# A change to a kernel

A Trainium2 kernel in Tile for eight cores. Each change is traced through the code before it is run; then its result is given, and at the end why.

## The inputs

From the reference program:

~~~python
kernel_name = 'mk_recurrent_d1_jaxref_r4_e9a0b2'
~~~

The reference program's inputs, by name, type and shape, before any split over the cores:

~~~text
L0_attn_x: bfloat16 [4, 1024, 256]
L0_attn_W_in: bfloat16 [8, 1024, 256]
L0_attn_conv_w: bfloat16 [8, 512, 4]
L0_attn_conv_b: bfloat16 [8, 512]
L0_attn_W_x: bfloat16 [8, 48, 512]
L0_attn_W_dt: bfloat16 [8, 512, 16]
L0_attn_b_dt: bfloat16 [8, 512]
L0_attn_A_log: bfloat16 [8, 512, 16]
L0_attn_D_par: bfloat16 [8, 512]
L0_attn_W_out: bfloat16 [8, 256, 512]
L0_ffn_Wr: bfloat16 [256, 8]
L0_ffn_W1: bfloat16 [8, 256, 1024]
L0_ffn_b1: bfloat16 [8, 1024]
L0_ffn_W2: bfloat16 [8, 1024, 256]
L0_ffn_b2: bfloat16 [8, 256]
~~~

## The kernel

This version passes the check below.

~~~python
from collections import deque
from contextlib import ExitStack
from concourse import mybir, bass
from concourse.libnrt import get_dma_mask_from_physical, logical_to_physical_core_id, PhysicalAddress
from concourse.masks import make_identity
BF = mybir.dt.bfloat16
F = mybir.dt.float32
ACT = mybir.ActivationFunctionType
OP = mybir.AluOpType
POOL = mybir.EngineType.Pool
DEPTH, T, TC, NCH = 8, 1024, 512, 2
NS = 16
FMAX = 3.4028234663852886e38
LIM = 1048576.0
XLIM = 1e24
MANUAL = {mybir.EngineType.Activation, mybir.EngineType.PE}
def input_shard_spec():
    row = ("core_a", "core_b")
    return {
        "L0_attn_x": (row, None, None),
        "L0_attn_conv_w": (None, "hbm", None),
        "L0_attn_conv_b": (None, "hbm"),
        "L0_attn_W_dt": (None, "hbm", None),
        "L0_attn_b_dt": (None, "hbm"),
        "L0_attn_A_log": (None, "hbm", None),
        "L0_attn_D_par": (None, "hbm"),
    }
def kernel(tc, ins, outs):
    nc = tc.nc
    V, S, G, PE, SY = nc.vector, nc.scalar, nc.gpsimd, nc.tensor, nc.sync
    I = {k[3:]: v for k, v in ins.items()}
    I = {k.replace("attn_", "").replace("ffn_", ""): v for k, v in I.items()}
    out = outs[0]
    hs = SY.partition_id() % 2
    hv = V.partition_id() % 2
    with ExitStack() as st:
        cst = st.enter_context(tc.sbuf_pool(name="cst", bufs=1))
        dram = st.enter_context(tc.tile_pool(name="dr", bufs=1, space=bass.MemoryType.DRAM))
        ps = st.enter_context(tc.psum_pool(name="ps", bufs=2))
        psb = st.enter_context(tc.psum_pool(name="psb", bufs=4))
        psy = st.enter_context(tc.psum_pool(name="psy", bufs=1))
        def cl_tile(shape, dt, name):
            return ps.tile(shape, dt, name=name, tag="cl")
        idb = cst.tile([128, 128], BF, name="idb")
        make_identity(nc, idb[:])
        idf = cst.tile([128, 128], F, name="idf")
        make_identity(nc, idf[:])
        onec = cst.tile([128, 1], BF, name="onec")
        V.memset(onec[:], 1.0)
        ones = cst.tile([1, 128], BF, name="ones")
        V.memset(ones[:], 1.0)
        pown = cst.tile([1, NCH, TC], F, name="pown")
        ppar = cst.tile([1, NCH, TC], F, name="ppar")
        x32 = cst.tile([128, 2, T], F, name="x32")
        xb = cst.tile([128, 2, 3 + T], BF, name="xb")
        xto = cst.tile([128, 4, 256], BF, name="xto")
        gate = cst.tile([128, 4, 256], BF, name="gate")
        acc = cst.tile([128, 4, 256], F, name="acc")
        xob = cst.tile([128, 2, 4, 128], BF, name="xob")
        oh = cst.tile([128, 4, 8], F, name="oh")
        b1c = cst.tile([128, 8, 8], F, name="b1c")
        ur = cst.tile([128, NCH, 2, TC], BF, name="ur")
        yr = cst.tile([128, NCH, 2, TC], BF, name="yr")
        dB_d = [dram.tile([128 * 8193], BF, name=f"dB_d{i}") for i in range(2)]
        C_d = [dram.tile([16, TC], BF, name=f"C_d{i}") for i in range(2)]
        every = dram.tile([128, NCH, 8, 512], BF, name="every")
        def full(d, r):
            return d[0:128 * r].rearrange("(k r) -> k r", r=r)
        def diag(d, r):
            return d[:].rearrange("(k r) -> k r", r=r + 1)[:, 0:r].rearrange("k (n m) -> k n m", m=128)[:, :, 0]
        rt = st.enter_context(tc.sbuf_pool(name="rt", bufs=1))
        wt = st.enter_context(tc.sbuf_pool(name="wt", bufs=2))
        w1p = st.enter_context(tc.sbuf_pool(name="w1p", bufs=1))
        cc = st.enter_context(tc.collective(replica_groups=[list(range(8))], shared_outs=[ur[:], yr[:], every[:], ppar[:]], sems=8))
        def exchange(dst, src, sem):
            for arm in tc.SwitchCoreId([POOL], n=128):
                pd = logical_to_physical_core_id(arm.logical ^ 1, 0, trn_type="TRN2")
                mask = get_dma_mask_from_physical(arm.pa.phys, pd)
                pa = PhysicalAddress.from_phys(pd)
                cc.remote_dma(dst, src, remote_sem=sem, pid=pa.pnc, routing_id=pa.rid, dma_engine_mask=mask)
            cc.wait_inc(sem, bin(mask).count("1"), acquire=[dst])
        def prep_load(l):
            wi = w1p.tile([128, 4, 256], BF, name="wi")
            for j in range(2):
                SY.dma_start(wi[:, j, :], I["W_in"][l, bass.ds(hs * 256 + j * 128, 128), :])
                SY.dma_start(wi[:, 2 + j, :], I["W_in"][l, bass.ds(hs * 256 + 512 + j * 128, 128), :])
            cw = w1p.tile([128, 2, 4], BF, name="cw")
            SY.dma_start(cw[:], I["conv_w"][l].rearrange("(b p) r -> p b r", p=128))
            al = w1p.tile([128, 2, 16], BF, name="al")
            SY.dma_start(al[:], I["A_log"][l].rearrange("(b p) r -> p b r", p=128))
            vec = w1p.tile([128, 3, 2], BF, name="vec")
            for j, nm in enumerate(("conv_b", "b_dt", "D_par")):
                SY.dma_start(vec[:, j, :], I[nm][l].rearrange("(b p) -> p b", p=128))
            wd = w1p.tile([128, 2, 16], BF, name="wd")
            SY.dma_start(wd[:], I["W_dt"][l].rearrange("(b p) r -> p b r", p=128))
            wo = w1p.tile([128, 2, 2, 256], BF, name="wo")
            wx = w1p.tile([48, 2, 256], BF, name="wx")
            for s in range(2):
                off = hs * 256 if s == 0 else hs * (-256) + 256
                SY.dma_start(wx[:, s, :], I["W_x"][l, :, bass.ds(off, 256)])
                for db in range(2):
                    SY.dma_start(wo[:, db, s, :], I["W_out"][l, db * 128:(db + 1) * 128, bass.ds(off, 256)])
            return wi, cw, al, vec, wd, wo, wx
        def prep(l, W, loads):
            wi, cw, al, vec, wd, wo, wx = loads
            bias = wt.tile([128, 2, 2], F, name="bias")
            V.tensor_copy(bias[:], vec[:, 0:2, :])
            W["bias"] = bias
            dcw = w1p.tile([128, 8, 128], BF, name="dcw")
            for b in range(2):
                G.tensor_tensor(dcw[:, 4 * b:4 * b + 4], idb[:].unsqueeze(1).to_broadcast([128, 4, 128]), cw[:, b, :].unsqueeze(2).to_broadcast([128, 4, 128]), OP.mult)
            A = wt.tile([128, 2, NS], F, name="A")
            S.activation(A[:], al[:], ACT.Exp)
            V.tensor_scalar(A[:], A[:], -1.0, None, OP.mult)
            W["A"] = A
            dD = wt.tile([128, 2, 128], BF, name="dD")
            G.tensor_tensor(dD[:], idb[:].unsqueeze(1).to_broadcast([128, 2, 128]), vec[:, 2, :].unsqueeze(2).to_broadcast([128, 2, 128]), OP.mult)
            W["dD"] = dD
            yield 1
            wxt = wt.tile([128, 4, 49], BF, name="wxt")
            V.memset(wxt[:, :, 48:49], 1.0)
            p = cl_tile([128, 4, 48], BF, "p_wx")
            for q in range(4):
                PE.transpose(p[:, q, :], wx[:, q // 2, (q % 2) * 128:(q % 2 + 1) * 128], idb[0:48, 0:48])
            S.activation(wxt[:, :, 0:48], p[:], ACT.Copy)
            W["wxt"] = wxt
            yield 1
            wdt = wt.tile([16, 2, 128], BF, name="wdt")
            p = cl_tile([16, 2, 128], BF, "p_wd")
            for cb in range(2):
                PE.transpose(p[:, cb, :], wd[:, cb, :], idb[:])
            S.activation(wdt[:], p[:], ACT.Copy)
            W["wdt"] = wdt
            yield 1
            wz = wt.tile([128, 2, 2, 128], BF, name="wz")
            p = cl_tile([128, 2, 2, 128], BF, "p_wz")
            for db in range(2):
                for cb in range(2):
                    PE.transpose(p[:, db, cb, :], wi[:, 2 + cb, db * 128:(db + 1) * 128], idb[:])
            S.activation(wz[:], p[:], ACT.Copy)
            W["wz"] = wz
            yield 1
            wk = wt.tile([128, 2, 2, 4, 128], BF, name="wk")
            for db in range(2):
                for cb in range(2):
                    p = cl_tile([128, 4, 128], F, "p_wk")
                    for k in range(4):
                        PE.matmul(p[:, k, :], wi[:, cb, db * 128:(db + 1) * 128], dcw[:, cb * 4 + k, :], start=True, stop=True)
                    S.activation(wk[:, db, cb], p[:], ACT.Copy)
                    yield 1
            W["wk"] = wk
            wot = wt.tile([128, 4, 2, 128], BF, name="wot")
            p = cl_tile([128, 4, 2, 128], BF, "p_wo")
            for q in range(4):
                for db in range(2):
                    PE.transpose(p[:, q, db, :], wo[:, db, q // 2, (q % 2) * 128:(q % 2 + 1) * 128], idb[:])
                if q == 1:
                    yield 1
            S.activation(wot[:], p[:], ACT.Copy)
            W["wot"] = wot
            yield 1
        def router():
            xo32 = rt.tile([128, 2, 4, 128], F, name="xo32")
            for db in range(2):
                V.tensor_copy(xo32[:, db].rearrange("p (c b) k -> p c (b k)", b=2), x32[:, db, :].rearrange("p (c h k) -> p c h k", h=2, k=256)[:, :, bass.ds(hv, 1), :].squeeze(2))
            G.tensor_copy(xob[:], xo32[:])
            wr32 = rt.tile([128, 2, 8], F, name="wr32")
            V.tensor_copy(wr32[:], wr[:])
            pl = cl_tile([128, 4, 8], F, "pl")
            for c in range(4):
                for db in range(2):
                    PE.matmul(pl[:, c, :], xo32[:, db, c, :], wr32[:, db, :], start=(db == 0), stop=(db == 1))
            lg = rt.tile([128, 4, 8], F, name="lg")
            V.tensor_copy(lg[:], pl[:])
            mx = rt.tile([128, 4], F, name="mx")
            V.reduce_max(mx[:], lg[:], axis=mybir.AxisListType.X)
            mxb = mx[:].unsqueeze(2).to_broadcast([128, 4, 8])
            yield 1
            sh = rt.tile([128, 4, 8], F, name="sh")
            V.tensor_tensor(sh[:], lg[:], mxb, OP.subtract)
            S.activation(sh[:], sh[:], ACT.Exp)
            sm = rt.tile([128, 4], F, name="sm")
            V.reduce_sum(sm[:], sh[:], axis=mybir.AxisListType.X)
            pm = rt.tile([128, 4], F, name="pm")
            V.reciprocal(pm[:], sm[:])
            rank = rt.tile([128, 4, 8], F, name="rank")
            for e in range(8):
                V.memset(rank[:, :, e], float(8 - e))
            V.tensor_tensor(oh[:], lg[:], mxb, OP.is_ge)
            V.tensor_tensor(oh[:], oh[:], rank[:], OP.mult)
            V.reduce_max(mx[:], oh[:], axis=mybir.AxisListType.X)
            V.tensor_tensor(oh[:], oh[:], mxb, OP.is_equal)
            V.tensor_tensor(oh[:], oh[:], pm[:].unsqueeze(2).to_broadcast([128, 4, 8]), OP.mult)
            yield 1
            pb = cl_tile([128, 8, 8], BF, "pb")
            for fb in range(8):
                PE.transpose(pb[:, fb, :], b1r[:, fb * 128:(fb + 1) * 128], idb[0:8, 0:8])
            V.tensor_copy(b1c[:], pb[:])
            yield 1
        with ExitStack() as s1:
            p1 = s1.enter_context(tc.sbuf_pool(name="p1", bufs=1))
            xt = p1.tile([128, 8, 256], BF, name="xt")
            for q in range(2):
                SY.dma_start(xt[:, 4 * q:4 * q + 4, :], I["x"][0].rearrange("(t p) d -> p t d", p=128)[:, 4 * q:4 * q + 4, :])
            loads0 = prep_load(0)
            wr = rt.tile([128, 2, 8], BF, name="wr")
            SY.dma_start(wr[:], I["Wr"][:, :].rearrange("(b p) e -> p b e", p=128))
            b1r = rt.tile([8, 1024], BF, name="b1r")
            SY.dma_start(b1r[:], I["b1"][:, :])
            z = p1.tile([128, 4096], BF, name="zeros")
            G.memset(z[:], 0.0)
            for d in dB_d:
                for hh in range(2):
                    SY.dma_start(full(d, 8192)[:, hh * 4096:(hh + 1) * 4096], z[:])
            st6 = p1.tile([128, 8, 6], F, name="st6")
            mv = p1.tile([128, 8, 2], F, name="mv")
            for t in range(8):
                V.bn_stats(st6[:, t, :], xt[:, t, :])
                V.bn_aggr(mv[:, t, :], st6[:, t, :])
            rstd = p1.tile([128, 8], F, name="rstd")
            V.tensor_scalar(rstd[:], mv[:, :, 1], 1e-5, None, OP.add)
            S.activation(rstd[:], rstd[:], ACT.Ln)
            S.activation(rstd[:], rstd[:], ACT.Exp, scale=-0.5)
            xn = p1.tile([128, 8, 256], F, name="xn")
            for t in range(8):
                V.tensor_scalar(xn[:, t, :], xt[:, t, :], mv[:, t, 0:1], rstd[:, t:t + 1], OP.subtract, OP.mult)
            V.memset(xb[:, :, 0:3], 0.0)
            for q in range(2):
                for db in range(2):
                    pt = cl_tile([128, 512], F, "pt")
                    for j in range(4):
                        PE.transpose(pt[:, j * 128:(j + 1) * 128], xn[:, 4 * q + j, db * 128:(db + 1) * 128], idf[:])
                    S.activation(xb[:, db, 3 + q * 512:3 + (q + 1) * 512], pt[:], ACT.Copy)
                    V.tensor_copy(x32[:, db, q * 512:(q + 1) * 512], pt[:])
            V.tensor_copy(xto[:].rearrange("p (c b) d -> p c b d", b=2), xt[:].rearrange("p (c h b) d -> p c h b d", h=2, b=2)[:, :, bass.ds(hv, 1), :, :].squeeze(2))
            Ws = {0: {}}
            for _ in prep(0, Ws[0], loads0):
                pass
        apool = st.enter_context(tc.sbuf_pool(name="apool", bufs=7))
        hpool = st.enter_context(tc.sbuf_pool(name="hpool", bufs=5))
        ctp = st.enter_context(tc.sbuf_pool(name="ctp", bufs=5))
        qp = st.enter_context(tc.sbuf_pool(name="qp", bufs=3))
        cl = st.enter_context(tc.sbuf_pool(name="cl", bufs=2))
        c1 = st.enter_context(tc.sbuf_pool(name="c1", bufs=1))
        def pre(l, c, W, R):
            i = l * NCH + c
            t0 = c * TC
            R["W"] = W
            u = cl.tile([128, 2, TC], BF, name="u")
            px = [cl_tile([128, TC], F, f"px{cb}") for cb in range(2)]
            for cb in range(2):
                for k in range(4):
                    for db in range(2):
                        PE.matmul(px[cb][:], W["wk"][:, db, cb, k, :], xb[:, db, t0 + k:t0 + k + TC], start=(k == 0 and db == 0), stop=(k == 3 and db == 1))
                    if k == 1 or (k == 3 and cb == 0):
                        yield 1
            for cb in range(2):
                S.activation(u[:, cb], px[cb][:], ACT.Silu, bias=W["bias"][:, 0, cb:cb + 1])
            V.tensor_scalar(u[:], u[:], LIM, None, OP.min)
            exchange(ur[:, c], u[:], cc.sems[c])
            R["u"] = u
            hold[0] = 1
            yield 1
            zs = cl.tile([128, 2, TC], BF, name="zs")
            pz = [cl_tile([128, TC], F, f"pz{cb}") for cb in range(2)]
            for cb in range(2):
                for db in range(2):
                    PE.matmul(pz[cb][:], W["wz"][:, db, cb, :], xb[:, db, 3 + t0:3 + t0 + TC], start=(db == 0), stop=(db == 1))
                if cb == 0:
                    yield 1
            for cb in range(2):
                S.activation(zs[:, cb], pz[cb][:], ACT.Silu)
            hold[0] = 0
            R["zs"] = zs
            yield 4
            us = [u[:, 0, :], u[:, 1, :], ur[:, c, 0, :], ur[:, c, 1, :]]
            pd = cl_tile([49, TC], F, "pd")
            for q in range(4):
                PE.matmul(pd[:], W["wxt"][:, q, :], us[q], start=(q == 0), stop=(q == 3))
            xd = c1.tile([49, TC], BF, name="xd")
            V.tensor_scalar(xd[:], pd[:], LIM, -LIM, OP.min, OP.max)
            cd, dd = C_d[i % 2], dB_d[i % 2]
            SY.dma_start(cd[:], xd[32:48, :])
            pbt = cl_tile([128, 4, NS], F, "pbt")
            for kb in range(4):
                for q in range(4):
                    PE.matmul(pbt[:, kb, :], us[q][:, kb * 128:(kb + 1) * 128], W["wxt"][:, q, 16:32], start=(q == 0), stop=(q == 3))
                if kb == 1:
                    yield 1
            bt = c1.tile([128, 4, NS], BF, name="bt")
            V.tensor_scalar(bt[:], pbt[:], LIM, -LIM, OP.min, OP.max)
            SY.dma_start(diag(dd, 8192), bt[:].rearrange("p b n -> p (b n)"))
            dB0 = qp.tile([128, 4, 4, 128], BF, name="dB")
            V.tensor_tensor(dB0[:], idb[:].unsqueeze(1).unsqueeze(1).to_broadcast([128, 4, 4, 128]), bt[:, :, 0:4].unsqueeze(3).to_broadcast([128, 4, 4, 128]), OP.mult)
            yield 1
            dl = cl.tile([128, 2, TC], BF, name="dl")
            pdt = [cl_tile([128, TC], F, f"pdt{cb}") for cb in range(2)]
            for cb in range(2):
                PE.matmul(pdt[cb][:], W["wdt"][:, cb, :], xd[0:16, :], start=True, stop=True)
            for cb in range(2):
                S.activation(dl[:, cb], pdt[cb][:], ACT.Softplus, bias=W["bias"][:, 1, cb:cb + 1])
            R["dB"] = [dB0]
            R["cb"] = []
            for q in range(4):
                if q > 0:
                    dB = qp.tile([128, 4, 4, 128], BF, name="dB")
                    SY.dma_start(dB[:], full(dd, 8192).rearrange("p (b n m) -> p b n m", n=16, m=128)[:, :, 4 * q:4 * q + 4, :])
                    R["dB"].append(dB)
                ct = qp.tile([128, 4, TC], BF, name="cbt")
                SY.dma_start(ct[:], cd[4 * q:4 * q + 4, :].unsqueeze(0).to_broadcast([128, 4, TC]))
                R["cb"].append(ct)
            yield 1
            du = c1.tile([128, 2, TC], BF, name="du")
            V.tensor_tensor(du[:], dl[:], u[:], OP.mult)
            R["dl"] = dl
            yield 1
            pT = cl_tile([128, 2, 4, 128], BF, "pT")
            for cb in range(2):
                for kb in range(4):
                    PE.transpose(pT[:, cb, kb, :], du[:, cb, kb * 128:(kb + 1) * 128], idb[:])
            duT = cl.tile([128, 2, 4, 128], BF, name="duT")
            S.activation(duT[:], pT[:], ACT.Copy)
            R["duT"] = duT
            yield 1
            yield 1
            xa = c1.tile([49, TC], BF, name="xa")
            S.activation(xa[:], xd[:], ACT.Abs)
            pm_ = cl_tile([1, TC], F, "pmass")
            for cb in range(2):
                PE.matmul(pm_[:], onec[:], zs[:, cb, :], start=(cb == 0), stop=False)
            PE.matmul(pm_[:], onec[0:49], xa[:], start=False, stop=True)
            if l == 0:
                S.activation(pown[:, c, :], pm_[:], ACT.Copy)
            else:
                ms = c1.tile([1, TC], F, name="ms")
                S.activation(ms[:], pm_[:], ACT.Copy)
                G.tensor_tensor(pown[:, c, :], pown[:, c, :], ms[:], OP.add)
            if l == DEPTH - 1:
                exchange(ppar[:, c], pown[:, c], cc.sems[6 + c])
            yield 1
        def post(l, c, R):
            W, py = R["W"], R["py"]
            t0 = c * TC
            yg = c1.tile([128, 2, TC], BF, name="yg")
            for cb in range(2):
                V.scalar_tensor_tensor(yg[:, cb], R["zs"][:, cb], LIM, py[:, cb], OP.min, OP.mult)
            exchange(yr[:, c], yg[:], cc.sems[2 + c])
            yield 4
            ys = [yg[:, 0, :], yg[:, 1, :], yr[:, c, 0, :], yr[:, c, 1, :]]
            po = [cl_tile([128, TC], F, f"po{db}") for db in range(2)]
            for db in range(2):
                for q in range(4):
                    PE.matmul(po[db][:], W["wot"][:, q, db, :], ys[q], start=(q == 0), stop=(q == 3))
                V.tensor_tensor(x32[:, db, t0:t0 + TC], po[db][:], x32[:, db, t0:t0 + TC], OP.add)
                if l < DEPTH - 1:
                    V.tensor_scalar(xb[:, db, 3 + t0:3 + t0 + TC], x32[:, db, t0:t0 + TC], XLIM, -XLIM, OP.min, OP.max)
                yield 1 if db == 0 else 2
        def moe_load(e):
            w1 = c1.tile([128, 2, 1024], BF, name="w1")
            w2 = c1.tile([128, 8, 256], BF, name="w2")
            b2 = c1.tile([1, 256], BF, name="b2")
            SY.dma_start(w1[:], I["W1"][e].rearrange("(b p) f -> p b f", p=128))
            SY.dma_start(w2[:], I["W2"][e].rearrange("(b p) f -> p b f", p=128))
            SY.dma_start(b2[:], I["b2"][e:e + 1, :])
            return w1, w2, b2
        def moe(e, loads):
            w1, w2, b2 = loads
            h = c1.tile([128, 8, 512], BF, name="h")
            for fb in range(8):
                ph = cl_tile([128, 512], F, "ph")
                for db in range(2):
                    PE.matmul(ph[:], w1[:, db, fb * 128:(fb + 1) * 128], xob[:, db].rearrange("p c k -> p (c k)"), start=(db == 0), stop=(db == 1))
                S.activation(h[:, fb, :], ph[:], ACT.Gelu, bias=b1c[:, fb, e:e + 1])
                hold[0] = 1 if fb < 7 else 0
                yield 1
            for c in range(4):
                po = cl_tile([128, 256], F, "po")
                for fb in range(8):
                    PE.matmul(po[:], h[:, fb, c * 128:(c + 1) * 128], w2[:, fb, :], start=(fb == 0), stop=False)
                    if fb == 3:
                        yield 1
                PE.matmul(po[:], ones[:], b2[:], start=False, stop=True)
                if e == 0:
                    V.tensor_scalar(acc[:, c, :], po[:], oh[:, c, e:e + 1], None, OP.mult)
                else:
                    V.scalar_tensor_tensor(acc[:, c, :], po[:], oh[:, c, e:e + 1], acc[:, c, :], OP.mult, OP.add)
                yield 1
            if e == 7:
                S.activation(gate[:], acc[:], ACT.Silu)
        def final(c):
            t0 = c * TC
            xf = c1.tile([128, 2, 256], F, name="xf")
            V.tensor_copy(xf[:], x32[:, :, t0:t0 + TC].rearrange("p b (h k) -> p b h k", h=2)[:, :, bass.ds(hv, 1), :].squeeze(2))
            init = 0.0 if c == 0 else pown[:, c - 1, TC - 1:TC]
            V.tensor_tensor_scan(pown[:, c, :], pown[:, c, :], ppar[:, c, :], init, OP.max, OP.max)
            ok = c1.tile([1, 256], BF, name="ok")
            V.tensor_scalar(ok[:].unsqueeze(1), pown[:, c, :].rearrange("p (h k) -> p h k", h=2)[:, bass.ds(hv, 1), :], 0.99 * LIM, None, OP.is_lt)
            pk = cl_tile([128, 2], F, "pk")
            for b in range(2):
                PE.matmul(pk[:, b:b + 1], ok[:, b * 128:(b + 1) * 128], onec[0:1], start=True, stop=True)
            keep = c1.tile([128, 2], F, name="keep")
            V.tensor_copy(keep[:], pk[:])
            yield 1
            pf = cl_tile([128, 2, 256], F, "pf")
            for b in range(2):
                for db in range(2):
                    PE.transpose(pf[:, b, db * 128:(db + 1) * 128], xf[:, db, b * 128:(b + 1) * 128], idf[:])
            s = c1.tile([128, 2, 256], F, name="sfin")
            V.tensor_scalar(s[:], pf[:], FMAX, -FMAX, OP.min, OP.max)
            o = c1.tile([128, 512], BF, name="o")
            for b in range(2):
                V.scalar_tensor_tensor(s[:, b], s[:, b], keep[:, b:b + 1], gate[:, 2 * c + b, :], OP.mult, OP.mult)
            V.tensor_tensor(o[:], s[:].rearrange("p b d -> p (b d)"), xto[:, 2 * c:2 * c + 2, :].rearrange("p b d -> p (b d)"), OP.add)
            inc = cc.remote_dma_broadcast_einops(every[:, c], o[:], remote_sem=cc.sems[4 + c], repeat="R p f -> S p R f")
            cc.wait_inc(cc.sems[4 + c], inc, acquire=[every[:, c]])
            for b in range(4):
                for hh in range(2):
                    (SY if hh == 0 else S).dma_start(out[b, t0 + 256 * hh:t0 + 256 * hh + 256, :].rearrange("(b p) d -> p b d", p=128), every[:, c, 2 * b + hh, :].rearrange("p (b d) -> p b d", b=2))
            yield 1
        hold = [0]
        class Side:
            def __init__(self, *gens):
                self.q, self.wait = deque(gens), 0
            def step(self):
                if self.wait > 0:
                    self.wait -= 1
                    return False
                while self.q:
                    d = next(self.q[0], None)
                    if d is None:
                        self.q.popleft()
                        continue
                    self.wait = d - 1
                    return True
                return False
            def drain(self):
                while self.q:
                    self.wait = 0
                    self.step()
        n = DEPTH * NCH
        LA, LAG, LB, NSTEP = 12, 8, 2, 32
        Rs = {0: {}}
        order = [(q, cb, j) for q in range(4) for cb in range(2) for j in range(4)]
        def emit_exp(i, s):
            R = Rs[i]
            q, cb, j = order[s]
            if j % 2 == 0:
                R.setdefault("a", {})[s // 2] = apool.tile([128, 2, TC], F, name="a")
            S.activation(R["a"][s // 2][:, j % 2, :], R["dl"][:, cb, :], ACT.Exp, scale=R["W"]["A"][:, cb, 4 * q + j:4 * q + j + 1])
        def emit_b(i, s):
            R = Rs[i]
            q, cb, j = order[s]
            bp = psb.tile([128, TC], F, name="bp")
            for kb in range(4):
                PE.matmul(bp[:, kb * 128:(kb + 1) * 128], R["duT"][:, cb, kb, :], R["dB"][q][:, kb, j, :], start=True, stop=True)
            R.setdefault("bs", {})[s] = bp
        def emit_y(i, s):
            R = Rs[i]
            q, cb, j = order[s]
            if s == 0:
                R["py"] = psy.tile([128, 2, TC], F, name="py")
            py = R["py"]
            if q == 0 and j == 0:
                PE.matmul(py[:, cb, :], R["W"]["dD"][:, cb, :], R["u"][:, cb, :], start=True, stop=False)
            PE.matmul(py[:, cb, :], idb[:], R["ct"].pop(s), start=False, stop=(q == 3 and j == 3))
        with tc.manual_schedule(engines=MANUAL):
            Side(pre(0, 0, Ws[0], Rs[0])).drain()
            exp_at, y_q = [0, 0], deque()
            hc = ml = None
            b_at = [0, 0]
            moe_at = {2 * e + 1: e for e in range(7)} | {14: 7}
            def advance_exp(i, s, most):
                while most > 0:
                    ei, es = exp_at
                    if ei >= n or ei * NSTEP + es > i * NSTEP + s + LA or ei not in Rs or "dl" not in Rs[ei]:
                        return
                    emit_exp(ei, es)
                    es += 1
                    exp_at[:] = [ei, es] if es < NSTEP else [ei + 1, 0]
                    most -= 1
            def advance_b(i, s):
                while b_at[0] * NSTEP + b_at[1] <= i * NSTEP + s + LB:
                    bi, bs = b_at
                    if bi >= n or bi not in Rs or "duT" not in Rs[bi]:
                        return
                    emit_b(bi, bs)
                    bs += 1
                    b_at[:] = [bi, bs] if bs < NSTEP else [bi + 1, 0]
            for i in range(n):
                l, c = divmod(i, NCH)
                chain, fill = [], []
                if i > 0:
                    def late(i=i):
                        yield LAG + 1
                        while any(a == i - 1 for a, _ in y_q):
                            yield 1
                        yield from post(*divmod(i - 1, NCH), Rs[i - 1])
                    chain.append(late())
                if i == 0:
                    fill.append(router())
                if c == 0 and l + 1 < DEPTH:
                    Ws[l + 1] = {}
                    fill.append(prep(l + 1, Ws[l + 1], prep_load(l + 1)))
                if i + 1 in moe_at:
                    ml = moe_load(moe_at[i + 1])
                if i in moe_at:
                    fill.append(moe(moe_at[i], mloads))
                mloads = ml
                if i + 1 < n:
                    ln, cn = divmod(i + 1, NCH)
                    Rs[i + 1] = {}
                    chain.append(pre(ln, cn, Ws[ln], Rs[i + 1]))
                if i == n - 1:
                    chain.append(final(0))
                chain, fill = Side(*chain), Side(*fill)
                if c == 0 and l + 1 < DEPTH:
                    fill.wait = 3
                new = cl.tile([128, 2, NS], F, name="hc")
                for s in range(NSTEP):
                    q, cb, j = order[s]
                    if not hold[0]:
                        advance_exp(i, s, 3 if s == 0 and i == 0 else 2)
                    while exp_at[0] < i or exp_at[0] == i and exp_at[1] <= s:
                        advance_exp(i, s, 1)
                    if s == NSTEP - 1:
                        chain.drain()
                        fill.drain()
                    R = Rs[i]
                    advance_b(i, s)
                    if j % 2 == 0:
                        H = hpool.tile([128, 2, TC], BF, name="H")
                    init = 0.0 if c == 0 else hc[:, cb, 4 * q + j:4 * q + j + 1]
                    V.tensor_tensor_scan(H[:, j % 2, :], R["a"][s // 2][:, j % 2, :], R["bs"].pop(s)[:], init, OP.mult, OP.add)
                    if j % 2 == 1:
                        R["a"].pop(s // 2)
                        if c < NCH - 1:
                            G.tensor_copy(new[:, cb, 4 * q + j - 1:4 * q + j + 1], H[:, :, TC - 1])
                        ct = ctp.tile([128, 2, TC], BF, name="ct")
                        G.tensor_tensor(ct[:], H[:], R["cb"][q][:, j - 1:j + 1, :], OP.mult)
                        R.setdefault("ct", {})
                        for k in range(2):
                            R["ct"][s - 1 + k] = ct[:, k, :]
                            y_q.append((i, s - 1 + k))
                    most = 2
                    while y_q and most > 0:
                        yi, ys_ = y_q[0]
                        if i * NSTEP + s - (yi * NSTEP + ys_) < LAG or (ys_ < 4 and yi == i and s < LAG + 3):
                            break
                        y_q.popleft()
                        emit_y(yi, ys_)
                        most -= 1
                    if s < NSTEP - 1:
                        busy = chain.step()
                        if not busy or s % 3 == 0:
                            fill.step()
                hc = new
            while y_q:
                emit_y(*y_q.popleft())
            Side(post(DEPTH - 1, 1, Rs[n - 1]), final(1)).drain()
~~~

## The check

Each version is built for the chip and then run in the instruction-level simulator with its race detector on. The run must end, and the outputs must be finite and agree with the reference within bounds. A version can fail by a data race, a semaphore race, a deadlock, NaN or inf, wrong values, a read of memory that it has not written, or a refusal by the build. The simulator fills memory that was never written with NaN and refuses most reads of bytes that still belong to an earlier tile. Tile gives a tile its slot at its first write; tiles of one tag take their slots in the order in which the code first writes them, while other ready work may be reordered; a deadlock over slots is found when the kernel is built.

## Change 1, to the kernel above

~~~diff
--- before.py
+++ after.py
@@ -237,7 +237,7 @@
             for _ in prep(0, Ws[0], loads0):
                 pass
         apool = st.enter_context(tc.sbuf_pool(name="apool", bufs=7))
-        hpool = st.enter_context(tc.sbuf_pool(name="hpool", bufs=5))
+        hpool = st.enter_context(tc.sbuf_pool(name="hpool", bufs=7))
         ctp = st.enter_context(tc.sbuf_pool(name="ctp", bufs=5))
         qp = st.enter_context(tc.sbuf_pool(name="qp", bufs=3))
         cl = st.enter_context(tc.sbuf_pool(name="cl", bufs=2))
@@ -248,19 +248,19 @@
             R["W"] = W
             u = cl.tile([128, 2, TC], BF, name="u")
             px = [cl_tile([128, TC], F, f"px{cb}") for cb in range(2)]
-            for cb in range(2):
-                for k in range(4):
-                    for db in range(2):
+            for db in range(2):
+                for cb in range(2):
+                    for k in range(4):
                         PE.matmul(px[cb][:], W["wk"][:, db, cb, k, :], xb[:, db, t0 + k:t0 + k + TC], start=(k == 0 and db == 0), stop=(k == 3 and db == 1))
-                    if k == 1 or (k == 3 and cb == 0):
+                    if db == 0 or cb == 0:
                         yield 1
             for cb in range(2):
                 S.activation(u[:, cb], px[cb][:], ACT.Silu, bias=W["bias"][:, 0, cb:cb + 1])
+            R["u"] = u
+            hold[0] = 1
+            yield 1
             V.tensor_scalar(u[:], u[:], LIM, None, OP.min)
             exchange(ur[:, c], u[:], cc.sems[c])
-            R["u"] = u
-            hold[0] = 1
-            yield 1
             zs = cl.tile([128, 2, TC], BF, name="zs")
             pz = [cl_tile([128, TC], F, f"pz{cb}") for cb in range(2)]
             for cb in range(2):
@@ -277,28 +277,28 @@
             pd = cl_tile([49, TC], F, "pd")
             for q in range(4):
                 PE.matmul(pd[:], W["wxt"][:, q, :], us[q], start=(q == 0), stop=(q == 3))
-            xd = c1.tile([49, TC], BF, name="xd")
-            V.tensor_scalar(xd[:], pd[:], LIM, -LIM, OP.min, OP.max)
-            cd, dd = C_d[i % 2], dB_d[i % 2]
-            SY.dma_start(cd[:], xd[32:48, :])
+            xd = cl.tile([49, TC], BF, name="xd")
+            R["xd"] = xd
             pbt = cl_tile([128, 4, NS], F, "pbt")
             for kb in range(4):
                 for q in range(4):
                     PE.matmul(pbt[:, kb, :], us[q][:, kb * 128:(kb + 1) * 128], W["wxt"][:, q, 16:32], start=(q == 0), stop=(q == 3))
                 if kb == 1:
                     yield 1
+            V.tensor_scalar(xd[:], pd[:], LIM, -LIM, OP.min, OP.max)
+            cd, dd = C_d[i % 2], dB_d[i % 2]
+            SY.dma_start(cd[:], xd[32:48, :])
+            yield 1
             bt = c1.tile([128, 4, NS], BF, name="bt")
             V.tensor_scalar(bt[:], pbt[:], LIM, -LIM, OP.min, OP.max)
             SY.dma_start(diag(dd, 8192), bt[:].rearrange("p b n -> p (b n)"))
-            dB0 = qp.tile([128, 4, 4, 128], BF, name="dB")
-            V.tensor_tensor(dB0[:], idb[:].unsqueeze(1).unsqueeze(1).to_broadcast([128, 4, 4, 128]), bt[:, :, 0:4].unsqueeze(3).to_broadcast([128, 4, 4, 128]), OP.mult)
-            yield 1
             dl = cl.tile([128, 2, TC], BF, name="dl")
             pdt = [cl_tile([128, TC], F, f"pdt{cb}") for cb in range(2)]
             for cb in range(2):
                 PE.matmul(pdt[cb][:], W["wdt"][:, cb, :], xd[0:16, :], start=True, stop=True)
             for cb in range(2):
                 S.activation(dl[:, cb], pdt[cb][:], ACT.Softplus, bias=W["bias"][:, 1, cb:cb + 1])
+            dB0 = qp.tile([128, 4, 4, 128], BF, name="dB")
             R["dB"] = [dB0]
             R["cb"] = []
             for q in range(4):
@@ -313,7 +313,7 @@
             du = c1.tile([128, 2, TC], BF, name="du")
             V.tensor_tensor(du[:], dl[:], u[:], OP.mult)
             R["dl"] = dl
-            yield 1
+            V.tensor_tensor(dB0[:], idb[:].unsqueeze(1).unsqueeze(1).to_broadcast([128, 4, 4, 128]), bt[:, :, 0:4].unsqueeze(3).to_broadcast([128, 4, 4, 128]), OP.mult)
             pT = cl_tile([128, 2, 4, 128], BF, "pT")
             for cb in range(2):
                 for kb in range(4):
@@ -323,12 +323,15 @@
             R["duT"] = duT
             yield 1
             yield 1
+        def mass(l, c, R):
             xa = c1.tile([49, TC], BF, name="xa")
-            S.activation(xa[:], xd[:], ACT.Abs)
+            S.activation(xa[:], R["xd"][:], ACT.Abs)
+            yield 1
             pm_ = cl_tile([1, TC], F, "pmass")
             for cb in range(2):
-                PE.matmul(pm_[:], onec[:], zs[:, cb, :], start=(cb == 0), stop=False)
+                PE.matmul(pm_[:], onec[:], R["zs"][:, cb, :], start=(cb == 0), stop=False)
             PE.matmul(pm_[:], onec[0:49], xa[:], start=False, stop=True)
+            yield 2
             if l == 0:
                 S.activation(pown[:, c, :], pm_[:], ACT.Copy)
             else:
@@ -348,13 +351,15 @@
             yield 4
             ys = [yg[:, 0, :], yg[:, 1, :], yr[:, c, 0, :], yr[:, c, 1, :]]
             po = [cl_tile([128, TC], F, f"po{db}") for db in range(2)]
-            for db in range(2):
-                for q in range(4):
-                    PE.matmul(po[db][:], W["wot"][:, q, db, :], ys[q], start=(q == 0), stop=(q == 3))
-                V.tensor_tensor(x32[:, db, t0:t0 + TC], po[db][:], x32[:, db, t0:t0 + TC], OP.add)
-                if l < DEPTH - 1:
-                    V.tensor_scalar(xb[:, db, 3 + t0:3 + t0 + TC], x32[:, db, t0:t0 + TC], XLIM, -XLIM, OP.min, OP.max)
-                yield 1 if db == 0 else 2
+            for db in range(3):
+                if db < 2:
+                    for q in range(4):
+                        PE.matmul(po[db][:], W["wot"][:, q, db, :], ys[q], start=(q == 0), stop=(q == 3))
+                if db > 0:
+                    V.tensor_tensor(x32[:, db - 1, t0:t0 + TC], po[db - 1][:], x32[:, db - 1, t0:t0 + TC], OP.add)
+                    if l < DEPTH - 1:
+                        V.tensor_scalar(xb[:, db - 1, 3 + t0:3 + t0 + TC], x32[:, db - 1, t0:t0 + TC], XLIM, -XLIM, OP.min, OP.max)
+                yield 1
         def moe_load(e):
             w1 = c1.tile([128, 2, 1024], BF, name="w1")
             w2 = c1.tile([128, 8, 256], BF, name="w2")
@@ -380,6 +385,7 @@
                     if fb == 3:
                         yield 1
                 PE.matmul(po[:], ones[:], b2[:], start=False, stop=True)
+                yield 1
                 if e == 0:
                     V.tensor_scalar(acc[:, c, :], po[:], oh[:, c, e:e + 1], None, OP.mult)
                 else:
@@ -467,6 +473,7 @@
             Side(pre(0, 0, Ws[0], Rs[0])).drain()
             exp_at, y_q = [0, 0], deque()
             hc = ml = None
+            ploads = prep_load(1)
             b_at = [0, 0]
             moe_at = {2 * e + 1: e for e in range(7)} | {14: 7}
             def advance_exp(i, s, most):
@@ -489,6 +496,7 @@
             for i in range(n):
                 l, c = divmod(i, NCH)
                 chain, fill = [], []
+                fill.append(mass(l, c, Rs[i]))
                 if i > 0:
                     def late(i=i):
                         yield LAG + 1
@@ -500,11 +508,13 @@
                     fill.append(router())
                 if c == 0 and l + 1 < DEPTH:
                     Ws[l + 1] = {}
-                    fill.append(prep(l + 1, Ws[l + 1], prep_load(l + 1)))
+                    fill.insert(0, prep(l + 1, Ws[l + 1], ploads))
+                elif c == 1 and l + 2 < DEPTH:
+                    ploads = prep_load(l + 2)
                 if i + 1 in moe_at:
                     ml = moe_load(moe_at[i + 1])
                 if i in moe_at:
-                    fill.append(moe(moe_at[i], mloads))
+                    fill.insert(0, moe(moe_at[i], mloads))
                 mloads = ml
                 if i + 1 < n:
                     ln, cn = divmod(i + 1, NCH)
@@ -513,8 +523,6 @@
                 if i == n - 1:
                     chain.append(final(0))
                 chain, fill = Side(*chain), Side(*fill)
-                if c == 0 and l + 1 < DEPTH:
-                    fill.wait = 3
                 new = cl.tile([128, 2, NS], F, name="hc")
                 for s in range(NSTEP):
                     q, cb, j = order[s]
~~~

### Trace

1. Hunks in order:
   - `hpool` goes from 5 to 7 bufs.
   - `pre`: the `px` loops become db-outer, with yields after (db,cb) = (0,0), (0,1), (1,0). The clamp and exchange of `u` move behind a yield.
   - `pre`: `xd` moves from `c1` to `cl` and its clamp goes after the `pbt` matmuls. The `dB0` tile call and its write move later, the write past the loop of DMAs into `dB` and `cbt`. One yield goes.
   - The mass block becomes generator `mass`, run from fill one chunk later (tag "cl", `pown`, `sems[6+c]`).
   - `post` evacuates `po[db-1]` one trip later. `moe` yields before its evacuation.
   - `prep_load` runs one chunk earlier (pool `w1p`). Fill order changes, and `fill.wait = 3` goes.

2. Space. An `H` tile is 2\*512\*2 = 2048 B per partition, so two more slots add 4096 B. `xd` is 1024 B: minus one slot in `c1`, plus two in `cl`, so +1024 B. Approximate pool sums: cst 40384, rt 6720, wt 17536, w1p 7360, apool 28672, hpool 14336, ctp 10240, qp 24576, cl 18688, c1 29856. The total is about 198368 B. The Trainium skill's SBUF page gives about 208 KiB usable (212992 B), so over 14 KB remains. `p1` is closed before the later pools open. Space closes.

3. `px` accumulation. For one cb the matmuls run db=0 k=0..3, then db=1 k=0..3. `start=(k == 0 and db == 0)` hits only the first and `stop=(k == 3 and db == 1)` only the last. The two groups are now interleaved: does one `first_mm` clear the other's bits? `px[0]` and `px[1]` are [128,512] fp32, one 2 KiB bank each, in two slots. The PSUM page limits the clearing to the output's bank, so the sums survive.

4. Two "cl" slots against fill. PE and ACT are in `MANUAL`, so their program order is fixed. Both `px` are open after (0,1), and a fill tile first written then would wait for ever. For i=0, (0,1) falls at s=1, a busy step with s%3=1, so no fill runs. For i≥1 `late` resumes at s=9; the last y of the previous chunk leaves at s=7 (39-31=8). `post` waits to s=13, runs s=13, 14, 15, and `pre` starts at s=16. (0,1) is at s=17, again no fill. At s=18 fill does run, but `px[0]` is then complete, so `Silu` of `px[0]` can free its slot without later PE work.

5. Can a fill tile be unfinished when `px[1]` is first written at s=17? For odd i up to 13, and for i=14, fill trips 1 to 8 are `ph`, then three trips per c. Trip 14, at s=15, is the evacuation of c=1, on V and not held by PE order. For even i from 2 to 12, `prep` uses trips 1 to 10, `xa` 11, `pm_` 12, the wait 13, and ACT's copy is trip 14 at s=15. No open tile crosses s=17. At s=18 for odd i up to 13, and for i=14, `po` c=2 opens and finishes after `pz[1]` at s=21, but `pz[0]` is complete by then and its `Silu` frees a slot. These close.

6. `pd` is now read after `pbt` is written, so both slots are held across a yield; at i=0, s=9 fill wants a "cl" tile. `V.tensor_scalar(xd[:], pd[:], ...)` depends only on finished `pd` matmuls, and V is not in `MANUAL`, so the slot comes free. `R["xd"]` is written in `pre` before `mass` of the next chunk reads it, and two slots suffice because each chunk's fill is drained at s=31.

7. Tag "dB". Both calls, `dB0 = qp.tile([128, 4, 4, 128], BF, name="dB")` and the loop's `dB = qp.tile(..., name="dB")`, carry one name in pool `qp`, `bufs=3`. Four tiles per chunk share three slots. Slots go at the first write, in code order within a tag. Which order is that now?
   - Before: `V.tensor_tensor(dB0[:], ...)` came first, then `SY.dma_start(dB[:], ...)` for q=1,2,3. So q=0,1,2 took the slots and q=3 waited for the last reader of q=0.
   - After: `dB0` is only created before the loop. The first writes are the DMAs for q=1, 2, 3; then, after `yield 1` and `du`, comes the write of `dB0`. The order is q=1,2,3,0.

8. Run it for `pre(0, 0, ...)`, drained before any other work. The DMAs for q=1, 2, 3 take slots 0, 1, 2. `V.tensor_tensor(dB0[:], ...)` then needs slot 0, that is, the end of the q=1 tile. Its readers are the matmuls in `emit_b` with `R["dB"][1]`. `order` runs q outermost, so s=0..7 read `R["dB"][0]` (which is `dB0`) and s=8..15 read `R["dB"][1]`. `advance_b` issues them in rising s on PE, whose order is manual.

9. Could anything break the circle? The `dB0` write waits for the release of q=1, which waits for PE at s=8..15. Those matmuls stand behind s=0..7 on PE, and those read `dB0`. V's freedom to run other ready work does not help, since the missing thing is a slot of this tag. The DMAs cannot be held back, since they come first in the tag's order. Nothing else occupies or frees these slots in the first chunk. The cycle is closed, and no timing avoids it.

10. Would a separate tag for `dB0` undo this? Tiles default to the variable's name, but here the explicit `name="dB"` is the same in both calls, and `cl_tile` passes `tag=` only where different names must share slots. One shared tag is the reading that fits.

11. Remaining places. `ploads` for l+2 is fetched at c=1 into `w1p`, after `prep(l+1)` was drained at the end of c=0. `dl`, `duT` and `dB0` are all emitted by the trip that ends `pT`, before the next chunk's `advance_b`. The clamp of `u` still precedes, in code, its exchange and the reads through `us`. `post` evacuates both `po` halves by db=2, and V frees `po[0]` without PE. No earlier fault appears.

12. Weighing: the cyclic wait over tag "dB" arises in the first chunk on every schedule, and a cycle over slots is found at the build. The remaining doubt is whether the two tiles really share one tag. The forecast is a deadlock.

Verdict before the run: it deadlocks (chance of passing: 6 in 100).

### Result

The version deadlocked.

~~~text
concourse.bass_interp.DeadlockException: Deadlock detected!
Tile wxt_2139 (needed by I-2140, InstMemset from kernel.py::121) is waiting for a slot of tag 'wxt' (without tag= or offset=, a tile's tag is its name) of pool 'wt' (bufs=2); all of that tag's slots are held by wxt_265, wxt_684.
Tile dB_538 (needed by I-555, InstTensorTensor from kernel.py::316) is waiting for a slot of tag 'dB' (without tag= or offset=, a tile's tag is its name) of pool 'qp' (bufs=3); all of that tag's slots are held by dB_541, dB_545, dB_549.
Tile cbt_551 (needed by I-552, InstDMACopy from kernel.py::310) is waiting for a slot of tag 'cbt' (without tag= or offset=, a tile's tag is its name) of pool 'qp' (bufs=3); all of that tag's slots are held by cbt_539, cbt_543, cbt_547.
Tile wi_1304 (needed by I-1305, InstDMACopy from kernel.py::85) is waiting for a slot of tag 'wi' (without tag= or offset=, a tile's tag is its name) of pool 'w1p' (bufs=1); all of that tag's slots are held by wi_567.
Tile dcw_2118 (needed by I-2119, InstTensorTensor from kernel.py::111) is waiting for a slot of tag 'dcw' (without tag= or offset=, a tile's tag is its name) of pool 'w1p' (bufs=1); all of that tag's slots are held by dcw_628.
Tile wd_1317 (needed by I-1318, InstDMACopy from kernel.py::95) is waiting for a slot of tag 'wd' (without tag= or offset=, a tile's tag is its name) of pool 'w1p' (bufs=1); all of that tag's slots are held by wd_580.
Tile w1_2098 (needed by I-2101, InstDMACopy from kernel.py::367) is waiting for a slot of tag 'w1' (without tag= or offset=, a tile's tag is its name) of pool 'c1' (bufs=1); all of that tag's slots are held by w1_590.
Tile w2_2099 (needed by I-2102, InstDMACopy from kernel.py::368) is waiting for a slot of tag 'w2' (without tag= or offset=, a tile's tag is its name) of pool 'c1' (bufs=1); all of that tag's slots are held by w2_591.
[cut]
~~~

## Trying a fix

Steps 7 to 9 found it: `dB_538` is q=0; `dB_541`, `dB_545`, `dB_549` are q=1 to 3. The cut list's other tiles queue behind. Here `dB0` is written before the loop again. For a hidden second cycle through "wot", the deleted `fill.wait = 3` comes back.

~~~diff
--- before.py
+++ after.py
@@ -300,4 +300,5 @@
                 S.activation(dl[:, cb], pdt[cb][:], ACT.Softplus, bias=W["bias"][:, 1, cb:cb + 1])
             dB0 = qp.tile([128, 4, 4, 128], BF, name="dB")
+            V.tensor_tensor(dB0[:], idb[:].unsqueeze(1).unsqueeze(1).to_broadcast([128, 4, 4, 128]), bt[:, :, 0:4].unsqueeze(3).to_broadcast([128, 4, 4, 128]), OP.mult)
             R["dB"] = [dB0]
             R["cb"] = []
@@ -314,5 +315,4 @@
             V.tensor_tensor(du[:], dl[:], u[:], OP.mult)
             R["dl"] = dl
-            V.tensor_tensor(dB0[:], idb[:].unsqueeze(1).unsqueeze(1).to_broadcast([128, 4, 4, 128]), bt[:, :, 0:4].unsqueeze(3).to_broadcast([128, 4, 4, 128]), OP.mult)
             pT = cl_tile([128, 2, 4, 128], BF, "pT")
             for cb in range(2):
@@ -524,4 +524,6 @@
                     chain.append(final(0))
                 chain, fill = Side(*chain), Side(*fill)
+                if c == 0 and l + 1 < DEPTH:
+                    fill.wait = 3
                 new = cl.tile([128, 2, NS], F, name="hc")
                 for s in range(NSTEP):
~~~

Only q=3 then waits, for q=0's eight steps. Without the wait, at i=2 ACT's `wot` copy (s=9) needs layer 0's slot, which PE frees at s=14, while `pm_` (s=11) needs `xa` behind that copy. With it the copy falls at s=12, `xa` at s=15, `pm_` at s=18. There `pm_` waits only for the `Silu` of `px[0]`. Space is unchanged. The risk is another hidden slot cycle. Chance of passing: 85 in 100.

The patched version passed the check.

The pass confirms that the two edits together clear the build and the simulated run; it was not run on a chip. The restored wait was not tested alone, so the cycle through `wot` stays derived. "Only q=3 then waits" holds in the first chunk alone: in a later chunk the DMA of q=2 also waits, for the last steps that read q=3 of the chunk before. The patch cures. It gives up the late write of `dB0` and the earlier start of `prep`; by the same derivation a third `wot` slot could replace the wait.

## Why change 1 failed

Tile gives slots of one tag in the code order of first writes. When a tag's slots are all held, a tile needed before any holder can be released must therefore be written before the last of them, or the tag needs another slot, or the tile a separate tag. The early write of `dB0` supplied that order before the change.

The second rule concerns engines in `MANUAL`: a write that waits for a slot also holds everything behind it on its engine. The old `wot` must be read before any PE work that depends on ACT work behind the new copy. Before the change, `fill.wait = 3` put that copy later, and no `mass` generator followed `prep`. This second cycle is derived from the code and was not run alone.

On a chip. The build stops while the instructions are being ordered, so no program exists and nothing reaches a chip.

The trace in hindsight. Steps 7 to 9 hold and decided it: the order q=1, 2, 3, then `dB0`, and the closed circle through PE. The message settles the doubt of step 10, since the shared name makes one tag.

One omission remains. Step 5 placed the trips of `prep` and `mass` but tested only "cl" tiles. It did not ask which slot the `wot` copy at trip 10, s=9, needs. That is the slot of the `wot` of two layers before, which `post` still reads at s=13 and s=14, with `xa` and `pm_` queued in between. The patched version passed with `fill.wait = 3` restored, but no run tested that hunk alone.

To carry over. When a change moves a tile's first write past first writes of the same tag, list the new order against `bufs` and ask whether the tile now last is needed before the others can be released. When work on manually ordered engines moves earlier, do the same for each tile it writes.
